# Moving the expert-mixture output transpose to another PSUM pair and relocating the wait that guards it between batches

A Trainium2 kernel in raw Bass, reviewed for correctness before it was run.

## The reference

~~~python
import numpy as np
import jax
import jax.numpy as jnp
def _softmax(x, axis=-1):
    return jax.nn.softmax(x, axis=axis)
def _gelu(x):
    return jax.nn.gelu(x, approximate=True)
def _silu(x):
    return jax.nn.silu(x)
def _sigmoid(x):
    return jax.nn.sigmoid(x)
def _layernorm(x, axis=-1, eps=1e-05):
    m = jnp.mean(x, axis=axis, keepdims=True)
    v = jnp.var(x, axis=axis, keepdims=True)
    return (x - m) / jnp.sqrt(v + eps)
def _scatter_add(tgt, idx, src, axis=0):
    return tgt.at[idx].add(src)
def _segment_sum(src, seg, n):
    return jax.ops.segment_sum(src, seg, n)
kernel_name = 'mk_prb_d2_jaxref_r8_62faa0'
def setup_inputs(seed: int=0):
    np.random.seed(seed)
    _w = jnp.asarray
    def _L0_attn_setup():
        import jax, jax.numpy as jnp
        import numpy as np
        INF = 1000000000.0
        D = 128
        key = jax.random.key(seed)
        k_enc, k_r = jax.random.split(key)
        encoding = jax.random.normal(k_enc, (8, 256, D), dtype=jnp.float32)
        R = jax.random.normal(k_r, (D, D), dtype=jnp.float32) / D
        return {'encoding': encoding, 'R': R}
    _L0_attn_in = _L0_attn_setup()
    def _L0_ffn_setup():
        import jax, jax.numpy as jnp
        import numpy as np
        H = 128
        M = 64
        E = 16
        TOP_K = 2
        SCALE = 2.5
        NORM_TOPK = True
        B, S = (1, 128)
        def _moe(x, gate_w, w_gate, w_up, w_down, ws_gate, ws_up, ws_down):
            T = x.shape[0]
            shared = jax.nn.silu(x @ ws_gate) * (x @ ws_up) @ ws_down
            scores = jax.nn.sigmoid(x.astype(jnp.float32) @ gate_w.T.astype(jnp.float32))
            topk_w, topk_idx = jax.lax.top_k(scores, TOP_K)
            if NORM_TOPK and TOP_K > 1:
                topk_w = topk_w / (topk_w.sum(-1, keepdims=True) + 1e-20)
            topk_w = topk_w * SCALE
            route = jnp.zeros((T, E), topk_w.dtype).at[jnp.arange(T)[:, None], topk_idx].set(topk_w)
            g = jnp.einsum('th,ehm->etm', x, w_gate)
            u = jnp.einsum('th,ehm->etm', x, w_up)
            eo = jnp.einsum('etm,emh->eth', jax.nn.silu(g) * u, w_down)
            routed = jnp.einsum('te,eth->th', route.astype(x.dtype), eo)
            return routed + shared
        key = jax.random.key(seed)
        ks = jax.random.split(key, 8)
        std = 0.02
        return {'hidden_states': jax.random.normal(ks[0], (B, S, H), jnp.float32), 'gate_w': jax.random.normal(ks[1], (E, H), jnp.float32) * std, 'w_gate': jax.random.normal(ks[2], (E, H, M), jnp.float32) * std, 'w_up': jax.random.normal(ks[3], (E, H, M), jnp.float32) * std, 'w_down': jax.random.normal(ks[4], (E, M, H), jnp.float32) * std, 'ws_gate': jax.random.normal(ks[5], (H, M), jnp.float32) * std, 'ws_up': jax.random.normal(ks[6], (H, M), jnp.float32) * std, 'ws_down': jax.random.normal(ks[7], (M, H), jnp.float32) * std}
    _L0_ffn_in = _L0_ffn_setup()
    def _L1_attn_setup():
        import jax, jax.numpy as jnp
        import numpy as np
        HIDDEN = 128
        HEADS = 16
        HEAD = HIDDEN // HEADS
        def _ternary_weight(key, shape):
            g = jax.random.normal(key, shape, dtype=jnp.float32)
            return jnp.where(jnp.abs(g) < 0.6, 0.0, jnp.sign(g)).astype(jnp.float32)
        def _tlin(x, w, s, b):
            return jnp.einsum('bsh,oh->bso', x, w) * s + b
        key = jax.random.key(seed)
        ks = jax.random.split(key, 10)
        x = jax.random.normal(ks[0], (2, 256, HIDDEN), dtype=jnp.float32)
        d = {'x': x}
        names = ['q', 'k', 'v', 'o']
        for i, n in enumerate(names):
            d[f'w_{n}'] = _ternary_weight(ks[1 + i], (HIDDEN, HIDDEN))
            d[f's_{n}'] = jnp.float32(0.02)
            d[f'b_{n}'] = jax.random.normal(ks[5 + i], (HIDDEN,), dtype=jnp.float32) * 0.02
        return d
    _L1_attn_in = _L1_attn_setup()
    def _L1_ffn_setup():
        import jax, jax.numpy as jnp
        import numpy as np
        B, S, D = (2, 128, 128)
        L, H = (64, 16)
        HD = L // H
        F, E, K = (256, 8, 2)
        THETA = 10000.0
        EPS = 1e-05
        def _rmsnorm(x, g):
            return x * g * jax.lax.rsqrt(jnp.mean(x * x, axis=-1, keepdims=True) + EPS)
        def _rope(t, pos):
            inv_freq = 1.0 / THETA ** (jnp.arange(0, HD, 2, dtype=jnp.float32) / HD)
            ang = pos[:, None].astype(jnp.float32) * inv_freq[None, :]
            cos, sin = (jnp.cos(ang), jnp.sin(ang))
            t1, t2 = (t[..., 0::2], t[..., 1::2])
            r1 = t1 * cos - t2 * sin
            r2 = t1 * sin + t2 * cos
            return jnp.stack([r1, r2], axis=-1).reshape(t.shape)
        def _forward(x, g1, g2, w_down, wq, wk, wv, w_up, router_w, w1, w2, w3):
            b, s, _ = x.shape
            pos = jnp.arange(s)
            h = _rmsnorm(x, g1)
            c = h @ w_down
            split = lambda t: t.reshape(b, s, H, HD).transpose(0, 2, 1, 3)
            q = _rope(split(c @ wq), pos)
            k = _rope(split(c @ wk), pos)
            v = split(c @ wv)
            scores = jnp.einsum('bhqd,bhkd->bhqk', q, k) / jnp.sqrt(jnp.float32(HD))
            causal = jnp.tril(jnp.ones((s, s), bool))
            scores = jnp.where(causal, scores, -jnp.inf)
            attn = jax.nn.softmax(scores, axis=-1)
            o = jnp.einsum('bhqk,bhkd->bhqd', attn, v).transpose(0, 2, 1, 3).reshape(b, s, L)
            x = x + o @ w_up
            res = x
            t = _rmsnorm(x, g2).reshape(-1, D)
            probs = jax.nn.softmax(t @ router_w, axis=-1)
            vals, idx = jax.lax.top_k(probs, K)
            w = vals / jnp.sum(vals, axis=-1, keepdims=True)
            gate = jnp.sum(jax.nn.one_hot(idx, E, dtype=t.dtype) * w[..., None], axis=1)
            hid = jax.nn.silu(jnp.einsum('td,edf->tef', t, w1)) * jnp.einsum('td,edf->tef', t, w3)
            y_e = jnp.einsum('tef,efd->ted', hid, w2)
            y = jnp.einsum('ted,te->td', y_e, gate)
            return res + y.reshape(b, s, D)
        key = jax.random.key(seed)
        ks = jax.random.split(key, 12)
        g = lambda k, shape, scale: jax.random.normal(k, shape, dtype=jnp.float32) * scale
        return {'x': g(ks[0], (B, S, D), 1.0), 'g1': jnp.ones((D,), jnp.float32), 'g2': jnp.ones((D,), jnp.float32), 'w_down': g(ks[1], (D, L), 0.02), 'wq': g(ks[2], (L, L), 0.02), 'wk': g(ks[3], (L, L), 0.02), 'wv': g(ks[4], (L, L), 0.02), 'w_up': g(ks[5], (L, D), 0.02), 'router_w': g(ks[6], (D, E), 0.02), 'w1': g(ks[7], (E, D, F), 0.02), 'w3': g(ks[8], (E, D, F), 0.02), 'w2': g(ks[9], (E, F, D), 0.02)}
    _L1_ffn_in = _L1_ffn_setup()
    _d = {'L0_attn_encoding': _L0_attn_in['encoding'], 'L0_attn_R': _L0_attn_in['R'], 'L0_ffn_gate_w': _L0_ffn_in['gate_w'], 'L0_ffn_w_gate': _L0_ffn_in['w_gate'], 'L0_ffn_w_up': _L0_ffn_in['w_up'], 'L0_ffn_w_down': _L0_ffn_in['w_down'], 'L0_ffn_ws_gate': _L0_ffn_in['ws_gate'], 'L0_ffn_ws_up': _L0_ffn_in['ws_up'], 'L0_ffn_ws_down': _L0_ffn_in['ws_down'], 'L1_attn_w_q': _L1_attn_in['w_q'], 'L1_attn_s_q': _L1_attn_in['s_q'], 'L1_attn_b_q': _L1_attn_in['b_q'], 'L1_attn_w_k': _L1_attn_in['w_k'], 'L1_attn_s_k': _L1_attn_in['s_k'], 'L1_attn_b_k': _L1_attn_in['b_k'], 'L1_attn_w_v': _L1_attn_in['w_v'], 'L1_attn_s_v': _L1_attn_in['s_v'], 'L1_attn_b_v': _L1_attn_in['b_v'], 'L1_attn_w_o': _L1_attn_in['w_o'], 'L1_attn_s_o': _L1_attn_in['s_o'], 'L1_attn_b_o': _L1_attn_in['b_o'], 'L1_ffn_g1': _L1_ffn_in['g1'], 'L1_ffn_g2': _L1_ffn_in['g2'], 'L1_ffn_w_down': _L1_ffn_in['w_down'], 'L1_ffn_wq': _L1_ffn_in['wq'], 'L1_ffn_wk': _L1_ffn_in['wk'], 'L1_ffn_wv': _L1_ffn_in['wv'], 'L1_ffn_w_up': _L1_ffn_in['w_up'], 'L1_ffn_router_w': _L1_ffn_in['router_w'], 'L1_ffn_w1': _L1_ffn_in['w1'], 'L1_ffn_w2': _L1_ffn_in['w2'], 'L1_ffn_w3': _L1_ffn_in['w3']}
    _x0 = _d['L0_attn_encoding']
    _d['L0_attn_encoding'] = jax.random.normal(jax.random.fold_in(jax.random.key(seed), 1), (4, 1024, 128), dtype=_x0.dtype)
    del _x0
    return _d
def reference(L0_attn_encoding, L0_attn_R, L0_ffn_gate_w, L0_ffn_w_gate, L0_ffn_w_up, L0_ffn_w_down, L0_ffn_ws_gate, L0_ffn_ws_up, L0_ffn_ws_down, L1_attn_w_q, L1_attn_s_q, L1_attn_b_q, L1_attn_w_k, L1_attn_s_k, L1_attn_b_k, L1_attn_w_v, L1_attn_s_v, L1_attn_b_v, L1_attn_w_o, L1_attn_s_o, L1_attn_b_o, L1_ffn_g1, L1_ffn_g2, L1_ffn_w_down, L1_ffn_wq, L1_ffn_wk, L1_ffn_wv, L1_ffn_w_up, L1_ffn_router_w, L1_ffn_w1, L1_ffn_w2, L1_ffn_w3):
    def _L0_attn_ref(encoding, R):
        import jax, jax.numpy as jnp
        import numpy as np
        INF = 1000000000.0
        D = 128
        b, n, d = encoding.shape
        encR = jnp.einsum('bnd,de->bne', encoding, R)
        scores = jnp.einsum('bnd,bmd->bnm', encR, encoding)
        mask = jnp.where(jnp.tril(jnp.ones((n, n), dtype=bool)), 0.0, -INF).astype(scores.dtype)
        A = jax.nn.softmax(scores + mask, axis=2)
        return jnp.einsum('bnm,bmd->bnd', A, encoding)
    def _L0_ffn_ref(hidden_states, gate_w, w_gate, w_up, w_down, ws_gate, ws_up, ws_down):
        import jax, jax.numpy as jnp
        import numpy as np
        H = 128
        M = 64
        E = 16
        TOP_K = 2
        SCALE = 2.5
        NORM_TOPK = True
        B, S = (1, 128)
        def _moe(x, gate_w, w_gate, w_up, w_down, ws_gate, ws_up, ws_down):
            T = x.shape[0]
            shared = jax.nn.silu(x @ ws_gate) * (x @ ws_up) @ ws_down
            scores = jax.nn.sigmoid(x.astype(jnp.float32) @ gate_w.T.astype(jnp.float32))
            topk_w, topk_idx = jax.lax.top_k(scores, TOP_K)
            if NORM_TOPK and TOP_K > 1:
                topk_w = topk_w / (topk_w.sum(-1, keepdims=True) + 1e-20)
            topk_w = topk_w * SCALE
            route = jnp.zeros((T, E), topk_w.dtype).at[jnp.arange(T)[:, None], topk_idx].set(topk_w)
            g = jnp.einsum('th,ehm->etm', x, w_gate)
            u = jnp.einsum('th,ehm->etm', x, w_up)
            eo = jnp.einsum('etm,emh->eth', jax.nn.silu(g) * u, w_down)
            routed = jnp.einsum('te,eth->th', route.astype(x.dtype), eo)
            return routed + shared
        b, s, h = hidden_states.shape
        x = hidden_states.reshape(-1, h)
        out = _moe(x, gate_w, w_gate, w_up, w_down, ws_gate, ws_up, ws_down)
        return out.reshape(b, s, h)
    def _L1_attn_ref(x, w_q, s_q, b_q, w_k, s_k, b_k, w_v, s_v, b_v, w_o, s_o, b_o):
        import jax, jax.numpy as jnp
        import numpy as np
        HIDDEN = 128
        HEADS = 16
        HEAD = HIDDEN // HEADS
        def _ternary_weight(key, shape):
            g = jax.random.normal(key, shape, dtype=jnp.float32)
            return jnp.where(jnp.abs(g) < 0.6, 0.0, jnp.sign(g)).astype(jnp.float32)
        def _tlin(x, w, s, b):
            return jnp.einsum('bsh,oh->bso', x, w) * s + b
        B, S, H = x.shape
        def split_heads(t):
            return t.reshape(B, S, HEADS, HEAD).transpose(0, 2, 1, 3)
        q = split_heads(_tlin(x, w_q, s_q, b_q))
        k = split_heads(_tlin(x, w_k, s_k, b_k))
        v = split_heads(_tlin(x, w_v, s_v, b_v))
        scores = jnp.einsum('bhqd,bhkd->bhqk', q, k) / jnp.sqrt(jnp.float32(HEAD))
        attn = jax.nn.softmax(scores, axis=-1)
        ctx = jnp.einsum('bhqk,bhkd->bhqd', attn, v)
        ctx = ctx.transpose(0, 2, 1, 3).reshape(B, S, H)
        return _tlin(ctx, w_o, s_o, b_o)
    def _L1_ffn_ref(x, g1, g2, w_down, wq, wk, wv, w_up, router_w, w1, w2, w3):
        import jax, jax.numpy as jnp
        import numpy as np
        B, S, D = (2, 128, 128)
        L, H = (64, 16)
        HD = L // H
        F, E, K = (256, 8, 2)
        THETA = 10000.0
        EPS = 1e-05
        def _rmsnorm(x, g):
            return x * g * jax.lax.rsqrt(jnp.mean(x * x, axis=-1, keepdims=True) + EPS)
        def _rope(t, pos):
            inv_freq = 1.0 / THETA ** (jnp.arange(0, HD, 2, dtype=jnp.float32) / HD)
            ang = pos[:, None].astype(jnp.float32) * inv_freq[None, :]
            cos, sin = (jnp.cos(ang), jnp.sin(ang))
            t1, t2 = (t[..., 0::2], t[..., 1::2])
            r1 = t1 * cos - t2 * sin
            r2 = t1 * sin + t2 * cos
            return jnp.stack([r1, r2], axis=-1).reshape(t.shape)
        def _forward(x, g1, g2, w_down, wq, wk, wv, w_up, router_w, w1, w2, w3):
            b, s, _ = x.shape
            pos = jnp.arange(s)
            h = _rmsnorm(x, g1)
            c = h @ w_down
            split = lambda t: t.reshape(b, s, H, HD).transpose(0, 2, 1, 3)
            q = _rope(split(c @ wq), pos)
            k = _rope(split(c @ wk), pos)
            v = split(c @ wv)
            scores = jnp.einsum('bhqd,bhkd->bhqk', q, k) / jnp.sqrt(jnp.float32(HD))
            causal = jnp.tril(jnp.ones((s, s), bool))
            scores = jnp.where(causal, scores, -jnp.inf)
            attn = jax.nn.softmax(scores, axis=-1)
            o = jnp.einsum('bhqk,bhkd->bhqd', attn, v).transpose(0, 2, 1, 3).reshape(b, s, L)
            x = x + o @ w_up
            res = x
            t = _rmsnorm(x, g2).reshape(-1, D)
            probs = jax.nn.softmax(t @ router_w, axis=-1)
            vals, idx = jax.lax.top_k(probs, K)
            w = vals / jnp.sum(vals, axis=-1, keepdims=True)
            gate = jnp.sum(jax.nn.one_hot(idx, E, dtype=t.dtype) * w[..., None], axis=1)
            hid = jax.nn.silu(jnp.einsum('td,edf->tef', t, w1)) * jnp.einsum('td,edf->tef', t, w3)
            y_e = jnp.einsum('tef,efd->ted', hid, w2)
            y = jnp.einsum('ted,te->td', y_e, gate)
            return res + y.reshape(b, s, D)
        return _forward(x, g1, g2, w_down, wq, wk, wv, w_up, router_w, w1, w2, w3)
    x = L0_attn_encoding
    xn = _layernorm(x, axis=-1)
    x = x + _L0_attn_ref(xn, L0_attn_R) + _L0_ffn_ref(xn, L0_ffn_gate_w, L0_ffn_w_gate, L0_ffn_w_up, L0_ffn_w_down, L0_ffn_ws_gate, L0_ffn_ws_up, L0_ffn_ws_down)
    xn = _layernorm(x, axis=-1)
    x = x + _L1_attn_ref(xn, L1_attn_w_q, L1_attn_s_q, L1_attn_b_q, L1_attn_w_k, L1_attn_s_k, L1_attn_b_k, L1_attn_w_v, L1_attn_s_v, L1_attn_b_v, L1_attn_w_o, L1_attn_s_o, L1_attn_b_o) + _L1_ffn_ref(xn, L1_ffn_g1, L1_ffn_g2, L1_ffn_w_down, L1_ffn_wq, L1_ffn_wk, L1_ffn_wv, L1_ffn_w_up, L1_ffn_router_w, L1_ffn_w1, L1_ffn_w2, L1_ffn_w3)
    return x
_drawn_inputs = setup_inputs
def setup_inputs(seed=0):
    import zlib
    import numpy as np
    out = dict(_drawn_inputs(seed))
    spreads = {'L1_ffn_g1': (1.0, 0.6), 'L1_ffn_g2': (1.0, 0.6)}
    factors = {'L0_ffn_gate_w': 8.0,
     'L0_ffn_w_gate': 7.871,
     'L0_ffn_w_up': 7.852,
     'L0_ffn_w_down': 7.807,
     'L0_ffn_ws_gate': 8.0,
     'L0_ffn_ws_up': 8.0,
     'L0_ffn_ws_down': 8.0,
     'L1_attn_w_q': 8.0,
     'L1_attn_b_q': 64.0,
     'L1_attn_w_k': 8.0,
     'L1_attn_b_k': 64.0,
     'L1_attn_w_v': 8.0,
     'L1_attn_b_v': 24.811,
     'L1_attn_w_o': 8.0,
     'L1_attn_b_o': 29.312,
     'L1_ffn_w_down': 8.0,
     'L1_ffn_wq': 8.0,
     'L1_ffn_wk': 8.0,
     'L1_ffn_wv': 8.0,
     'L1_ffn_w_up': 8.0,
     'L1_ffn_router_w': 8.0,
     'L1_ffn_w1': 8.0,
     'L1_ffn_w2': 8.0,
     'L1_ffn_w3': 8.0}
    for name, (base, spread) in spreads.items():
        noise = np.random.default_rng([zlib.crc32(name.encode()), seed]).standard_normal(out[name].shape)
        drawn = base * np.exp(spread * noise) if base else spread * noise
        out[name] = jnp.asarray(drawn.astype(out[name].dtype))
    for name, factor in factors.items():
        out[name] = (out[name] * factor).astype(out[name].dtype)
    return out
~~~

## The kernel before

This version passed the check below.

Parts that the change does not touch are left out, as marked.

~~~python
from contextlib import ExitStack
import numpy as np
import concourse.bass as bass
from concourse import mybir
F32 = mybir.dt.float32
BF16 = mybir.dt.bfloat16
ALU = mybir.AluOpType
ACT = mybir.ActivationFunctionType
AX_X = mybir.AxisListType.X
P = 128
B, S, D = 4, 1024, 128
T = S // P
HALF = 512
HEADS = 16
PARTS = 3
HD = 8
HF = HD + 1
HDC = 4
HFC = HDC + 1
ROWS = PARTS * PARTS * HF
ROWSC = PARTS * PARTS * HFC
GH = 4
GROUPS = HEADS // GH
GR = GH * PARTS * HF
GRC = GH * PARTS * HFC
CW = P // GH
OC = GH * HF
MR = GH * PARTS
E0, M0 = 16, 64
E1, M1 = 8, 256
L = 64
C0 = (E0 + 1) * M0 // P + 1
C1 = E1 * M1 // P
CHUNKS = C0 + C1
STEPS = 2 * CHUNKS
EPS = 1e-5
ROUTE_SCALE = 2.5
ROUTE_EPS = 1e-20
NEG = -1e30
THETA = 10000.0
def constants():
# ... lines 42 to 68 left out
    rev0 = np.tile(E0 - np.arange(E0), (P, 1))
    rev1 = np.tile(E1 - np.arange(E1), (P, 1))
# ... lines 71 to 80 left out
def build(nc, h):
    with ExitStack() as ctx:
        def sb(name, cols, dt=F32):
            return ctx.enter_context(nc.sbuf_tensor(name, [P, cols], dt))
        def sem(name):
            return ctx.enter_context(nc.semaphore(name))
# ... lines 87 to 174 left out
        PC = T * GROUPS * GRC
# ... lines 176 to 185 left out
        ps = [ctx.enter_context(nc.psum_tensor(f"ps{n}", [P, S], F32)) for n in range(4)]
# ... lines 187 to 196 left out
        N_FIRST = 4
        N_WEIGHTS = 17
        CREDIT = 2
        DVE_STEPS = 97
        FRONT_STEPS = 45
        M_STEPS = 5
        TURN_X, ENCODE, TILES, LOGITS = 2, 3, 4, 4 + 3 * T
        FRONT = LOGITS + 1
        AHEAD = 8
        FRONT_PS = 3
        Y_BANK, SPREAD_BANK, LOGIT_BANK = 4, 5, 2
        def front_stages(step):
            return [AHEAD + k for k in range(FRONT - AHEAD) if k * 2 * C1 // (FRONT - AHEAD) == step]
        QKV_C_BANKS = (2, 3, 6, 7)
        PIECES = [[(j, t, half, lo, min(lo + HALF, (t + 1) * P if causal else S))
                   for j in range(GH) for t in range(T) for half, lo in enumerate(range(0, (t + 1) * P if causal else S, HALF))]
                  for causal in (False, True)]
        UNITS = [[(kc, j, max(kc * P, half * HALF) if causal else half * HALF, (half + 1) * HALF)
                  for kc in range(T) for j in range(GH) for half in range(2) if not (causal and kc * P >= (half + 1) * HALF)]
                 for causal in (False, True)]
        NP, NU = [len(p) for p in PIECES], [len(u) for u in UNITS]
        UNIT_BANKS = (0, 1, 2), (0, 1)
        PIECE_BANKS, MORE_BANK = (6, 7), 2
        LAST_BANKS = (0, 1, 2) + PIECE_BANKS
        SIDE_BANK = 3
        PRELUDE, EARLY = 10, 12
# ... lines 223 to 234 left out
        TURNS = 2 * GH + 1
        def plan(kind, g):
# ... lines 237 to 250 left out
            else:
                todo[0] = end[:1] + pieces[:2] + end[1:2] + pieces[2:6] + end[2:3] + pieces[6:8] + end[3:] + pieces[8:PRELUDE]
                hi = (55, 41)[kind]
                if kind == 1 and g < 2:
                    spread([("stack", g + 2, m, side) for m in range(TURNS) for side in "qk"], 4, 44)
                spread(pieces[PRELUDE:], 2, hi)
# ... lines 257 to 259 left out
        ST_PSUM, P_READY = ("st_psum", "st_psum_causal"), ("p_ready", "p_ready_causal")
        def pieces_before(b, kind, g):
            return b * GROUPS * sum(NP) + kind * GROUPS * NP[0] + g * NP[kind]
        @block.sync
        def _(sp):
            loads = [(const_b[:], h["const_b"]), (const_f[:], h["const_f"]), (R_w[:], h["R"]), (gate0[:], h["gate0"]),
                     (wg0[:], h["wg0"]), (wu0[:], h["wu0"]), (wd0[:, 0:(C0 - 1) * D], h["wd0a"]), (wd0[0:M0, (C0 - 1) * D:], h["wd0b"]),
                     (wqkv[:], h["wqkv"]), (wo[:], h["wo"]), (scale4[:], h["scale4"].partition_broadcast(P)),
                     (bias4[:], h["bias4"].partition_broadcast(P)), (g1[:], h["g1"]), (g2[:], h["g2"].partition_broadcast(P)),
                     (w_down[:], h["w_down"]), (wqkv1[0:L, :], h["wqkv1"]), (w_up[0:L, :], h["w_up"]), (router[:], h["router"]),
                     (wg1[:], h["wg1"]), (wu1[:], h["wu1"]), (wd1[:], h["wd1"])]
            x_view = h["x"].rearrange("b (t p) d -> b p t d", p=P)
            out_view = h["out"].rearrange("b (t p) d -> b p t d", p=P)
            sp.dma_start(x_b[:].rearrange("p (t d) -> p t d", d=D), x_view[0]).then_inc(s["x_in"], 16)
            assert len(loads) == N_FIRST + N_WEIGHTS
            for n, (dst, src) in enumerate(loads):
                sp.dma_start(dst, src).then_inc(s["first_in" if n < N_FIRST else "weights_in"], 16)
            def store(b):
                sp.wait_ge(s["x1_ready"], 2 * b + 2)
                sp.dma_start(out_view[bass.ds(b, 1)].rearrange("b p t d -> (b p) t d"),
                             res[:].rearrange("p (t d) -> p t d", d=D)).then_inc(s["out_stored"], 16)
            def max_rows(b):
                for kind, features in enumerate((HF, HFC)):
                    a = 2 * b + kind
                    with sp.Fori(0, GROUPS) as g:
                        sp.wait_ge(s["mt_ready"], a * GROUPS + g + 1)
                        for j in range(GH):
                            rows = slice(features - 1, features + 2 * PARTS * features, PARTS * features)
                            sp.dma_start(qT[rows, bass.ds((g * GH + j) * S, S)], mT[j * PARTS:(j + 1) * PARTS, :]).then_inc(s["m_rows"], 16)
            with sp.Fori(0, B - 1) as b:
                max_rows(b)
                sp.wait_ge(s["qc_psum"], (b + 1) * GROUPS * TURNS)
                sp.dma_start(x_b[:].rearrange("p (t d) -> p t d", d=D),
                             x_view[bass.ds(b + 1, 1)].rearrange("b p t d -> (b p) t d")).then_inc(s["x_in"], 16)
                store(b)
            max_rows(B - 1)
            store(B - 1)
            sp.wait_ge(s["out_stored"], 16 * B + 16)
        @block.gpsimd
        def _(pool):
            with pool.Fori(0, B) as b:
                for kind, (ready, values, hd) in enumerate((("parts_ready", v_tok, HD), ("parts_c_ready", v_c, HDC))):
                    a = 2 * b + kind
                    with pool.Fori(0, GROUPS) as g:
                        pool.wait_ge(s[ready], b + 1)
                        pool.wait_ge(s["pv_done"], CREDIT + (a * GROUPS + g) * T)
                        pool.tensor_copy(v_st[:, :, :, 0:hd], values.rearrange("p (t n) -> p t n", t=T)
                                         [:, :, bass.ds(g * GH * hd, GH * hd)].rearrange("p t (j c) -> p t j c", c=hd)).then_inc(s["v_staged"], 1)
        @block.vector
        def _(dve):
            dve.memset(v_ones[:], 0.0).then_inc(s["max_done"], CREDIT)
            dve.memset(routes[:], 0.0).then_inc(s["pv_done"], CREDIT)
            dve.memset(kp[:, :, 1:, HD:HF], 0.0).then_inc(s["norm_done"], CREDIT)
            dve.memset(kp[:, :, 0, HD:HF], 1.0).then_inc(s["kc_ready"], CREDIT)
            dve.memset(tops[:, 0:T], 0.0).then_inc(s["out_stored"], 16)
            dve.memset(tops[:, T:], 0.0).then_inc(s["stack_ready"], CREDIT)
            dve.wait_ge(s["max_done"], CREDIT)
            dve.wait_ge(s["pv_done"], CREDIT)
            dve.memset(rt[:, :, 0, E0:E0 + 1], 1.0).then_inc(s["setup_done"], 1)
            dve.memset(v_st[:, :, :, HD:HF], 1.0).then_inc(s["setup_done"], 1)
            dve.wait_ge(s["first_in"], 16 * N_FIRST)
            def tiles(ap):
                return ap.rearrange("p (t c) -> p t c", t=T)
            def statistics(st, src):
                for t in range(T):
                    st.done(dve.bn_stats(stats[:, 6 * t:6 * t + 6], src[:, t * D:(t + 1) * D]))
                st.wait()
                even, odd = field[:, :, 1], field[:, :, 4]
                st.done(dve.tensor_tensor(means, even, odd, ALU.add))
                st.done(dve.tensor_tensor(apart, even, odd, ALU.subtract))
                st.done(dve.tensor_tensor(variances, field[:, :, 2], field[:, :, 5], ALU.add))
                st.wait()
                st.done(dve.tensor_scalar(means, means, 0.5, None, ALU.mult))
                st.done(dve.scalar_tensor_tensor(apart, apart, 0.25, apart, ALU.mult, ALU.mult))
                st.wait()
                st.done(dve.scalar_tensor_tensor(variances, variances, 1.0 / D, apart, ALU.mult, ALU.add))
                st.wait()
            field = stats[:].rearrange("p (t k) -> p t k", k=6)
# ... lines 338 to 342 left out
            def variance(st, src, done):
                statistics(st, src)
                dve.tensor_scalar(var[:], variances, EPS, None, ALU.add).then_inc(s[done], 1)
            def normalise(src, dst, done):
                for t in range(T):
# ... lines 348 to 390 left out
            def mixture(b, base, chunks, hid_rows, beside=None):
                for n in range(2 * chunks):
                    k = STEPS * b + base + n
                    m = hid_rows(n % chunks)
                    dve.wait_ge(s["sg_ready"], k + 1)
                    dve.tensor_tensor(gu[n % 2][0:m, :], sg[n % 2][0:m, :], ps[n % 2][0:m, HALF:], ALU.mult).then_inc(s["gu_ready"], 1)
                    if base + n >= 2:
                        dve.wait_ge(s["down_done"], k - 1)
# ... lines 399 to 403 left out
            def front(b, stage):
# ... lines 405 to 413 left out
                elif TILES <= stage < LOGITS and part == 0:
                    dve.wait_ge(s["s0_psum"], b * T + t + 1)
                    dve.tensor_reduce(nmax0[:, t:t + 1], ps[FRONT_PS][:, 0:(t + 1) * P], AX_X, ALU.max, negate=True).then_inc(s["max0_ready"], 1)
                elif TILES <= stage < LOGITS and part == 2:
                    dve.wait_ge(s["p0_ready"], b * T + t + 1)
# ... lines 419 to 421 left out
                    dve.scalar_tensor_tensor(x0[:, t * D:(t + 1) * D], ps[FRONT_PS][:, 0:D], rsum[:, t:t + 1],
                                             x_b[:, t * D:(t + 1) * D], ALU.mult, ALU.add).then_inc(s["o0_used"], 1)
            LN_STEPS = 14
            def front_routes(b):
# ... lines 426 to 434 left out
            def batch(b, last):
# ... lines 436 to 461 left out
                def maxima(kind, g):
                    G = (2 * b + kind) * GROUPS + g
                    ms = Steps(dve, s["m_steps"], G * M_STEPS)
                    dve.wait_ge(s["max_done"], CREDIT + pieces_before(b, kind, g) + NP[kind])
                    m, r = nm[:, 0], m_rest[:].rearrange("p (t j) -> p t j", j=GH)
                    two = T // 2 if kind == 1 else 0
# ... lines 468 to 489 left out
                def beside(kind, g, step):
                    G = (2 * b + kind) * GROUPS + g
                    after, later = (kind, g + 1) if step < GROUPS - 1 else (1, 0)
                    for what, *how in sum(plan(kind, step), []):
                        if what == "piece":
                            piece(after, later, how[0])
                        elif what == "maxima":
                            maxima(after, later)
                        elif what == "stack" and how[2] == "k":
                            stack_keys(how[0], how[1])
                        elif what == "outputs" and how[0] == 1:
                            outputs(G - 1, *((g - 1, kind) if step > 0 else (GROUPS - 1, 0)))
                def attentions(following):
# ... lines 503 to 509 left out
                    for g in range(GROUPS):
                        beside(1, g, g)
                    if following is not None:
                        front(following, 0)
                        front(following, 1)
                    outputs((2 * b + 2) * GROUPS - 1, GROUPS - 1, 1)
                def outputs(G, g, kind):
                    hd, dst = ((HD, heads_out), (HDC, heads_c))[kind]
                    dve.wait_ge(s["ot_psum"], G + 1)
                    o = bank(SIDE_BANK)[:, 0:T * OC].rearrange("p (t j c) -> p t j c", j=GH, c=HF)
                    inv = rsum_g[:].rearrange("p (t j) -> p t j", j=GH)
                    dve.reciprocal(inv, o[:, :, :, HD]).then_inc(s["rsum_done"], 1)
                    dve.wait_ge(s["rsum_done"], G + 1)
                    dst = tiles(dst)[:, :, bass.ds(g * GH * hd, GH * hd)].rearrange("p t (j d) -> p t j d", d=hd)
                    dve.tensor_tensor(dst, o[:, :, :, 0:hd], inv.unsqueeze(3).to_broadcast([P, T, GH, hd]), ALU.mult).then_inc(s["norm_done"], 1)
                mixture(b, 0, C0, lambda c: P if c < C0 - 1 else M0)
                dve.wait_ge(s["ytok_psum"], 2 * b + 1)
                dve.wait_ge(s["o0_used"], b * T + T)
                dve.tensor_tensor(x1[:], x0, ps[0][:], ALU.add).then_inc(s["x1_ready"], 1)
                dve.wait_ge(s["x1_ready"], 2 * b + 1)
                variance(st, x1, "var_ready")
                inverse_deviation(st, "std_ready", 3 * b + 1)
                normalise(x1, xn, "tok_ready")
                st.done(dve.tensor_tensor(var[:], rstd[:], rstd[:], ALU.mult))
                st.wait()
                st.done(dve.tensor_tensor(var[:], var[:], variances, ALU.mult))
                st.wait()
                dve.tensor_scalar(var[:], var[:], EPS, None, ALU.add).then_inc(s["var_ready"], 1)
                st.done(dve.memset(qp[:, :, :, HD:HF], 0.0))
                for t in range(T):
                    dve.wait_ge(s["qkv_psum"], T * b + t + 1)
                    for n, dst in enumerate((q_tok, k_tok, v_tok)):
                        ins = dve.scalar_tensor_tensor(dst[:, t * D:(t + 1) * D], bank(t % 2)[:, n * D:(n + 1) * D], scale4[:, n:n + 1],
                                                       bias4[:, n * D:(n + 1) * D], ALU.mult, ALU.add)
                    ins.then_inc(s["qkv_used"], 1)
                dve.wait_ge(s["qkv_used"], T * b + T)
                split(heads4(q_tok), heads4(k_tok), qp, kp, HD, 2 * b).then_inc(s["parts_ready"], 1)
                inverse_deviation(st, "std_ready", 3 * b + 2, rstd_c)
# ... lines 548 to 562 left out
                over = lambda c: c.unsqueeze(2).to_broadcast([P, T, 2 * HEADS, 2])
                for out_half, (first, second, op) in enumerate(((cos, sin, ALU.subtract), (sin, cos, ALU.add))):
                    st.done(dve.tensor_tensor(left4, pairs[:, :, :, :, 0], over(first), ALU.mult))
                    st.done(dve.tensor_tensor(right4, pairs[:, :, :, :, 1], over(second), ALU.mult))
# ... lines 567 to 578 left out
                dve.wait_ge(s["out_stored"], 16 * b + 16)
                st.done(dve.tensor_tensor(res[:], xn[:], ps[1][:], ALU.add))
                st.wait()
                statistics(st, res)
                st.done(dve.tensor_tensor(var[:], means, means, ALU.mult))
                st.wait()
                dve.scalar_tensor_tensor(var[:], var[:], EPS, variances, ALU.add, ALU.add).then_inc(s["var_ready"], 1)
                inverse_deviation(st, "std_ready", 3 * b + 3)
                for t in range(T):
                    ins = dve.scalar_tensor_tensor(q_tok[:, t * D:(t + 1) * D], res[:, t * D:(t + 1) * D], rstd[:, t:t + 1], g2[:],
                                                   ALU.mult, ALU.mult)
                ins.then_inc(s["tok_ready"], 1)
                if not last:
                    front(b + 1, 6)
                st.done(dve.scalar_tensor_tensor(x1[:], ps[2][:], scale4[:, 3:4], x1[:], ALU.mult, ALU.add))
                st.wait()
                st.done(dve.tensor_tensor(tiles(x1[:]), tiles(x1[:]), bias4[:, 3 * D:4 * D].unsqueeze(1).to_broadcast([P, T, D]), ALU.add))
                st.wait()
                st.done(dve.tensor_tensor(x1[:], x1[:], res[:], ALU.add))
                z = small[:, 0:T * E1].rearrange("p (t e) -> p t e", e=E1)
                prob = small[:, T * E0:T * E0 + T * E1].rearrange("p (t e) -> p t e", e=E1)
                wide1 = lambda c: c.unsqueeze(2).to_broadcast([P, T, E1])
                logits = bank(LOGIT_BANK)[:, 0:T * E1].rearrange("p (t e) -> p t e", e=E1)
                dve.wait_ge(s["logit_psum"], 2 * b + 2)
                st.done(dve.tensor_reduce(tops[:, 0:T], logits, AX_X, ALU.max))
                st.wait()
                dve.tensor_tensor(z, logits, wide1(tops[:, 0:T]), ALU.subtract).then_inc(s["shift1_ready"], 1)
                dve.wait_ge(s["e_ready"], 2 * b + 2)
                st.done(dve.tensor_reduce(tops[:, T:2 * T], z, AX_X, ALU.add))
                st.wait()
                st.done(dve.reciprocal(tops[:, 0:T], tops[:, T:2 * T]))
                st.wait()
                st.done(dve.tensor_tensor(prob, z, wide1(tops[:, 0:T]), ALU.mult))
                st.wait()
                top2(st, prob, E1, rev1, 1.0, 0.0)
                if not last:
                    front(b + 1, 7)
                mixture(b, 2 * C0, C1, lambda c: P, None if last else b + 1)
                if not last:
                    front_routes(b + 1)
                dve.wait_ge(s["ytok_psum"], 2 * b + 2)
                dve.tensor_tensor(res[:], x1[:], ps[0][:], ALU.add).then_inc(s["x1_ready"], 1)
                assert st.n == DVE_STEPS, st.n
            for stage in range(LOGITS):
                front(0, stage)
            front_routes(0)
            dve.wait_ge(s["weights_in"], 16 * N_WEIGHTS)
            dve.tensor_scalar(w_down[:], w_down[:], g1[:, 0:1], None, ALU.mult).then_inc(s["setup_done"], 1)
            with dve.Fori(0, B - 1) as b:
                batch(b, False)
            batch(B - 1, True)
        @block.scalar
        def _(act):
            act.wait_ge(s["first_in"], 16 * N_FIRST)
            def root(b, n):
                act.wait_ge(s["var_ready"], 3 * b + n + 1)
                act.activation(var[:], var[:], ACT.Sqrt).then_inc(s["std_ready"], 1)
            def evacuate(b, n, dst, rows=P):
                act.wait_ge(s["tokT_psum"], 4 * b + n + 1)
                act.activation(dst[0:rows, :], ps[0][0:rows, :], ACT.Copy).then_inc(s["tokT_ready"], 1)
            def front(b, stage):
                t, part = divmod(stage - TILES, 3)
# ... lines 641 to 644 left out
                elif stage == TURN_X:
                    act.wait_ge(s["xT_psum"], b + 1)
                    act.activation(xnT[:], ps[FRONT_PS][:], ACT.Copy).then_inc(s["xT_ready"], 1)
                elif stage == ENCODE:
                    act.wait_ge(s["encr_psum"], b + 1)
                    act.activation(encR, ps[FRONT_PS][:], ACT.Copy).then_inc(s["encr_ready"], 1)
                elif stage == LOGITS:
                    act.wait_ge(s["logit_psum"], 2 * b + 1)
                    act.activation(small[:, 0:T * E0], ps[FRONT_PS][:, 0:T * E0], ACT.Exp, scale=-1.0).then_inc(s["e_ready"], 1)
                elif stage >= TILES and part == 0:
                    act.wait_ge(s["max0_ready"], b * T + t + 1)
                    act.activation(p0[t % 2][:, 0:keys], ps[FRONT_PS][:, 0:keys], ACT.Exp, bias=nmax0[:, t:t + 1],
                                   accum_out=sum0[:, t:t + 1]).then_inc(s["p0_ready"], 1)
                elif stage >= TILES and part == 1:
                    act.wait_ge(s["pt_psum"], b * T + t + 1)
                    act.activation(pT0[:, 0:keys], ps[FRONT_PS][:, 0:keys], ACT.Copy).then_inc(s["pt_ready"], 1)
            def mixture(b, which, base, chunks, hid_rows, beside=None):
                for n in range(2 * chunks):
                    m = hid_rows(n % chunks)
                    act.wait_ge(s["gu_psum"], STEPS * b + base + n + 1)
                    act.activation(sg[n % 2][0:m, :], ps[n % 2][0:m, 0:HALF], ACT.Silu).then_inc(s["sg_ready"], 1)
                    if n == 0:
                        routes_out(b, which)
# ... lines 668 to 671 left out
                leave(b, which, 1)
            def leave(b, which, half):
                act.wait_ge(s["down_done"], STEPS * b + (half + 1) * (C0, C1)[which] + (0, 2 * C0)[which])
                act.activation(yT[:, half * HALF:(half + 1) * HALF], bank(Y_BANK), ACT.Copy).then_inc(s["y_ready"], 1)
            def routes_out(b, n):
                act.wait_ge(s["rt_psum"], 2 * b + n + 1)
                act.activation(routeT[0:PARTS * CW, :], bank(SPREAD_BANK)[0:PARTS * CW, :].bitcast(BF16), ACT.Copy).then_inc(s["rt_ready"], 1)
            def batch(b, last):
# ... lines 680 to 705 left out
                def outputs(G):
                    act.wait_ge(s["pv_done"], CREDIT + (G + 1) * T)
                    act.activation(o_sb[:], ps[2][:], ACT.Copy).then_inc(s["o_evac"], 1)
                def group(kind, g, step):
                    G = (2 * b + kind) * GROUPS + g
# ... lines 711 to 713 left out
                    for i, (kc, j, lo, hi) in enumerate(UNITS[kind]):
# ... lines 715 to 722 left out
                        if j == 0:
                            act.wait_ge(s["pv_done"], CREDIT + G * T + kc - 1)
                        act.activation(slot(kc % 2 * GH + j)[:, lo:hi], bank(banks[i % len(banks)])[:, 0:hi - lo], ACT.Exp,
                                       scale=SCALES[kind]).then_inc(s[P_READY[kind]], 1)
                SCALES = float(1.0 / np.sqrt(np.float32(HD))), float(1.0 / np.sqrt(np.float32(HDC)))
# ... lines 728 to 739 left out
                act.wait_ge(s["ct_psum"], b + 1)
                act.activation(cT[0:L, :], ps[2][0:L, :], ACT.Copy).then_inc(s["ct_ready"], 1)
                k_parts(2 * b, "qkv_used", (b + 1) * T, heads4(k_tok), kp, HD)
                stacks(0)
# ... lines 744 to 768 left out
        def _(pe):
            pe.wait_ge(s["first_in"], 16 * N_FIRST)
            pe.wait_ge(s["setup_done"], 2)
            def turn(src, width=D, dst=ps[0], done="tokT_psum"):
                for t in range(T):
                    to, tile = dst[0:width, t * P:(t + 1) * P], src[:, t * width:(t + 1) * width]
                    ins = pe.transpose(to, tile, ident_f) if width == D else pe.matmul(to, tile, ident_f, start=True, stop=True)
                ins.then_inc(s[done], 1)
            def front(b, stage):
# ... lines 778 to 787 left out
                elif stage == LOGITS:
# ... lines 789 to 791 left out
                    ins.then_inc(s["logit_psum"], 1)
                elif stage >= TILES and part == 0:
                    if t == 0:
                        pe.wait_ge(s["encr_ready"], b + 1)
# ... lines 796 to 800 left out
                    pe.matmul(to[:, t * P:keys], ident_b, mask_q, start=False, stop=True, skip_group_check=True).then_inc(s["s0_psum"], 1)
                elif stage >= TILES and part == 1:
                    pe.wait_ge(s["p0_ready"], b * T + t + 1)
                    for j in range(t + 1):
                        ins = pe.transpose(to[:, j * P:(j + 1) * P], p0[t % 2][:, j * P:(j + 1) * P], ident_f)
                    ins.then_inc(s["pt_psum"], 1)
                elif stage >= TILES:
# ... lines 808 to 813 left out
                dst = bank(SPREAD_BANK).bitcast(BF16)
                for t in range(T):
                    ins = pe.transpose(dst[0:PARTS * CW, t * P:(t + 1) * P], routes[:, t * PARTS * CW:(t + 1) * PARTS * CW], ident_b)
                ins.then_inc(s["rt_psum"], 1)
                pe.wait_ge(s["rt_ready"], 2 * b + n + 1)
            def mixture(b, which, base, chunks, hid_rows, wg, wu, wd, spread, xT, beside=None):
                def down(n):
                    half, c = n // chunks, n % chunks
                    m = hid_rows(c)
                    if c == 0 and half == 1:
                        pe.wait_ge(s["y_ready"], 4 * b + 2 * which + 1)
                    pe.wait_ge(s["hid_ready"], STEPS * b + base + n + 1)
                    pe.matmul(bank(Y_BANK), wd[0:m, c * D:(c + 1) * D], hid[n % 2][0:m, :],
                              start=c == 0, stop=c == chunks - 1).then_inc(s["down_done"], 1)
                for n in range(2 * chunks):
                    half, c = n // chunks, n % chunks
                    m = hid_rows(c)
                    tok = slice(half * HALF, (half + 1) * HALF)
                    pe.matmul(ps[n % 2][0:m, 0:HALF], wg[:, c * P:c * P + m], xT[:, tok], start=True, stop=True)
                    pe.matmul(ps[n % 2][0:m, HALF:], wu[:, c * P:c * P + m], xT[:, tok], start=True, stop=True).then_inc(s["gu_psum"], 1)
                    if n == 0:
                        routes_in(b, which)
                    for stage in front_stages(n) if beside is not None else ():
                        front(beside, stage)
                    if n >= 1:
                        down(n - 1)
                    pe.matmul(bank(SPREAD_BANK)[0:m, :], spread(c, m), routeT[0:PARTS * CW, tok], start=True, stop=True).then_inc(s["spread_psum"], 1)
                down(2 * chunks - 1)
                pe.wait_ge(s["y_ready"], 4 * b + 2 * which + 2)
                for t in range(T):
                    ins = pe.transpose(ps[0][:, t * P:(t + 1) * P], yT[:, t * P:(t + 1) * P], ident_f)
                ins.then_inc(s["ytok_psum"], 1)
            def batch(b, last):
                def turn_parts(parts, g, rows, dst):
                    for t in range(T):
                        at = (t * GROUPS + g) * rows
                        ins = pe.transpose(dst[0:GR, t * P:(t + 1) * P], parts[:, at:at + GR], ident_b)
                    return ins
                def stacks(g, n):
                    pe.wait_ge(s["stack_ready"], (b * GROUPS + g) * (2 + 2 * GH) + n - 1 + CREDIT)
                    dst = ps[n % 2 * 2]
                    if n < 2:
                        ins = turn_parts((q_parts, k_parts)[n], g, GR, dst[:, 0:HALF].bitcast(BF16))
                    else:
                        j = n // 2 - 1
                        for half in range(2):
                            ins = pe.matmul(dst[:, half * HALF:(half + 1) * HALF], (pick_q, pick_k)[n % 2][0:GR, j * P:(j + 1) * P],
                                            (q_turn, k_turn)[n % 2][:, half * HALF:(half + 1) * HALF], start=True, stop=True)
                    ins.then_inc(s["stack_psum"], 1)
                def stacks_c(g, m, side):
                    count = (b * GROUPS + g) * TURNS + m
                    late = 1 if g == 0 and m >= 2 else 0
                    if side == "q":
                        if m >= 1 or g >= 1:
                            pe.wait_ge(s["qc_ready"], count - late)
                        if g >= 1:
                            pe.wait_ge(s["kc_ready"], count + CREDIT)
                        parts, pick, turned_parts, done = q_parts_c, pick_qc, q_turn_c, "qc_psum"
                    else:
                        if g >= 1:
                            pe.wait_ge(s["qc_ready"], count + 1)
                        else:
                            pe.wait_ge(s["kc_ready"], count - late + CREDIT)
                        parts, pick, turned_parts, done = k_parts_c, pick_kc, k_turn_c, "kc_psum"
                    if m == 0:
# ... lines 879 to 886 left out
                def piece(kind, g, i):
# ... lines 888 to 890 left out
                    if i >= gone and not (kind == 0 and i == EARLY):
                        pe.wait_ge(s["max_done"], CREDIT + pieces_before(b, kind, g) + i - gone + 1)
                    ins = pe.matmul(dst[:, 0:n], head(qT, g, j)[:, t * P:(t + 1) * P], head(kT, g, j)[:, lo:hi], start=True, stop=True)
                    if kind == 1 and hi == (t + 1) * P:
# ... lines 895 to 924 left out
                def outputs(G, half):
                    if half == 0:
                        pe.wait_ge(s["norm_done"], CREDIT + G)
                        pe.wait_ge(s["o_evac"], G + 1)
                    for t in range(half * T // 2, (half + 1) * T // 2):
# ... lines 930 to 932 left out
                def group(kind, g, step):
                    G = (2 * b + kind) * GROUPS + g
# ... lines 935 to 938 left out
                    for i in range(NU[kind] + 1):
                        if i == 1:
                            pe.wait_ge(s["m_rows"], 16 * GH * (G + 1))
                            if (kind, step) == (0, GROUPS - 1):
                                pe.wait_ge(s["qc_ready"], b * GROUPS * TURNS + TURNS)
                                pe.wait_ge(s["kc_ready"], b * GROUPS * TURNS + TURNS + CREDIT)
                        if i >= 1:
                            kc, j, lo, hi = UNITS[kind][i - 1]
# ... lines 947 to 949 left out
                        for what, *how in todo[i]:
# ... lines 951 to 954 left out
                            elif what == "stack":
                                if how[1:] == [0, "q"] and how[0] > 0:
                                    pe.wait_ge(s["norm_done"], CREDIT + G)
                                if how == [0, 1, "k"]:
                                    pe.wait_ge(s["mt_ready"], G + 1)
                                stacks_c(*how)
                            elif what == "piece":
                                if how[0] == 0:
                                    pe.wait_ge(s["mt_ready"], G + 1)
                                if how[0] == 0 and after == 1:
                                    pe.wait_ge(s["qc_ready"], (b * GROUPS + later + 1) * TURNS)
                                    pe.wait_ge(s["kc_ready"], (b * GROUPS + later + 1) * TURNS + CREDIT)
                                if how[0] == EARLY and after == 0 and step > 0:
                                    pe.wait_ge(s["norm_done"], CREDIT + G)
                                piece(after, later, how[0])
                            else:
                                maxima(after, later)
                def attentions():
# ... lines 973 to 975 left out
                    for n in range(each):
                        stacks(0, n)
                    pe.wait_ge(s["stack_ready"], CREDIT + b * GROUPS * each + each)
                    pe.wait_ge(s["parts_c_ready"], b + 1)
                    pe.wait_ge(s["k_cast"], 6 * b + 6)
# ... lines 981 to 986 left out
                    maxima(0, 0)
                    pe.wait_ge(s["stack_ready"], CREDIT + (b + 1) * GROUPS * each)
                    group(0, 0, 0)
                    with pe.Fori(1, GROUPS - 1) as g:
# ... lines 991 to 1001 left out
                for half in range(2):
                    ins = pe.matmul(ps[2][0:L, half * HALF:(half + 1) * HALF], w_down[:], xnT[:, half * HALF:(half + 1) * HALF], start=True, stop=True)
                ins.then_inc(s["ct_psum"], 1)
                for t in range(T):
# ... lines 1006 to 1020 left out
                for t in range(T):
                    ins = pe.matmul(ps[2][:, t * D:(t + 1) * D], heads_outT[:, t * P:(t + 1) * P], wo[:], start=True, stop=True)
                ins.then_inc(s["proj_psum"], 1)
                if not last:
                    front(b + 1, 3)
                pe.wait_ge(s["norm_done"], CREDIT + (2 * b + 2) * GROUPS)
                turn(heads_c, L)
                if not last:
                    front(b + 1, 4)
                pe.wait_ge(s["tokT_ready"], 4 * b + 3)
                for t in range(T):
                    ins = pe.matmul(ps[1][:, t * D:(t + 1) * D], heads_cT[:, t * P:(t + 1) * P], w_up[0:L, :], start=True, stop=True)
                ins.then_inc(s["proj_psum"], 1)
                if not last:
                    front(b + 1, 5)
                pe.wait_ge(s["tok_ready"], 2 * b + 2)
                turn(q_tok)
                if not last:
                    front(b + 1, 6)
                pe.wait_ge(s["tokT_ready"], 4 * b + 4)
                for t in range(T):
                    ins = pe.matmul(bank(LOGIT_BANK)[:, t * E1:(t + 1) * E1], tT[:, t * P:(t + 1) * P], router[:], start=True, stop=True)
                ins.then_inc(s["logit_psum"], 1)
                if not last:
                    front(b + 1, 7)
                mixture(b, 1, 2 * C0, C1, lambda c: P, wg1, wu1, wd1, lambda c, m: sel1[0:PARTS * CW, (c // 2) * P:(c // 2) * P + m], tT,
                        None if last else b + 1)
                pe.wait_ge(s["x1_ready"], 2 * b + 2)
            for stage in range(FRONT):
                front(0, stage)
            pe.wait_ge(s["weights_in"], 16 * N_WEIGHTS)
            pe.wait_ge(s["setup_done"], 3)
            with pe.Fori(0, B - 1) as b:
                batch(b, False)
            batch(B - 1, True)
def kernel(**inputs):
    import ml_dtypes
    import concourse.bacc as bacc
    from concourse.bass_utils import run_bass_kernel_spmd as run
    i = {k: np.asarray(v) for k, v in inputs.items()}
    cb, cf = constants()
    side = lambda w: w.transpose(1, 0, 2).reshape(w.shape[1], -1)
    rows = lambda w: w.reshape(-1, P, D).transpose(1, 0, 2).reshape(P, -1)
    a = {
        "const_b": cb.astype(ml_dtypes.bfloat16), "const_f": cf,
        "x": i["L0_attn_encoding"], "R": i["L0_attn_R"], "gate0": i["L0_ffn_gate_w"].T,
# ... lines 1067 to 1079 left out
    for name, v in a.items():
        v = np.ascontiguousarray(v)
        arrays[f"in_{name}"] = v
        h[name] = nc.dram_tensor(f"in_{name}", v.shape, mybir.dt.from_np(v.dtype), kind="ExternalInput").ap()
    h["out"] = nc.dram_tensor("out_0", (B, S, D), F32, kind="ExternalOutput").ap()
# ... lines 1085 to 1088 left out
~~~

## The change

The tensor engine used to stop at the end of each batch until the vector engine had added the transposed mixture output from `ps[0]`. The change puts that transpose in `ps[1]`. The next batch's first gate/up matmuls into `ps[0]` and its route turn can then start while the final add is still reading. The wait moves to step 1 of the first mixture, the first place where `ps[1]` is written again. An initial credit on `x1_ready` lets batch 0 pass the same wait.

~~~diff
--- before.py
+++ after.py
@@ -274,9 +274,9 @@
             assert len(loads) == N_FIRST + N_WEIGHTS
             for n, (dst, src) in enumerate(loads):
                 sp.dma_start(dst, src).then_inc(s["first_in" if n < N_FIRST else "weights_in"], 16)
             def store(b):
-                sp.wait_ge(s["x1_ready"], 2 * b + 2)
+                sp.wait_ge(s["x1_ready"], CREDIT + 2 * b + 2)
                 sp.dma_start(out_view[bass.ds(b, 1)].rearrange("b p t d -> (b p) t d"),
                              res[:].rearrange("p (t d) -> p t d", d=D)).then_inc(s["out_stored"], 16)
             def max_rows(b):
                 for kind, features in enumerate((HF, HFC)):
@@ -310,8 +310,9 @@
             dve.memset(v_ones[:], 0.0).then_inc(s["max_done"], CREDIT)
             dve.memset(routes[:], 0.0).then_inc(s["pv_done"], CREDIT)
             dve.memset(kp[:, :, 1:, HD:HF], 0.0).then_inc(s["norm_done"], CREDIT)
             dve.memset(kp[:, :, 0, HD:HF], 1.0).then_inc(s["kc_ready"], CREDIT)
+            dve.memset(nmax0[:], 0.0).then_inc(s["x1_ready"], CREDIT)
             dve.memset(tops[:, 0:T], 0.0).then_inc(s["out_stored"], 16)
             dve.memset(tops[:, T:], 0.0).then_inc(s["stack_ready"], CREDIT)
             dve.wait_ge(s["max_done"], CREDIT)
             dve.wait_ge(s["pv_done"], CREDIT)
@@ -524,10 +525,10 @@
                     dve.tensor_tensor(dst, o[:, :, :, 0:hd], inv.unsqueeze(3).to_broadcast([P, T, GH, hd]), ALU.mult).then_inc(s["norm_done"], 1)
                 mixture(b, 0, C0, lambda c: P if c < C0 - 1 else M0)
                 dve.wait_ge(s["ytok_psum"], 2 * b + 1)
                 dve.wait_ge(s["o0_used"], b * T + T)
-                dve.tensor_tensor(x1[:], x0, ps[0][:], ALU.add).then_inc(s["x1_ready"], 1)
-                dve.wait_ge(s["x1_ready"], 2 * b + 1)
+                dve.tensor_tensor(x1[:], x0, ps[1][:], ALU.add).then_inc(s["x1_ready"], 1)
+                dve.wait_ge(s["x1_ready"], CREDIT + 2 * b + 1)
                 variance(st, x1, "var_ready")
                 inverse_deviation(st, "std_ready", 3 * b + 1)
                 normalise(x1, xn, "tok_ready")
                 st.done(dve.tensor_tensor(var[:], rstd[:], rstd[:], ALU.mult))
@@ -616,9 +617,9 @@
                 mixture(b, 2 * C0, C1, lambda c: P, None if last else b + 1)
                 if not last:
                     front_routes(b + 1)
                 dve.wait_ge(s["ytok_psum"], 2 * b + 2)
-                dve.tensor_tensor(res[:], x1[:], ps[0][:], ALU.add).then_inc(s["x1_ready"], 1)
+                dve.tensor_tensor(res[:], x1[:], ps[1][:], ALU.add).then_inc(s["x1_ready"], 1)
                 assert st.n == DVE_STEPS, st.n
             for stage in range(LOGITS):
                 front(0, stage)
             front_routes(0)
@@ -828,8 +829,10 @@
                 for n in range(2 * chunks):
                     half, c = n // chunks, n % chunks
                     m = hid_rows(c)
                     tok = slice(half * HALF, (half + 1) * HALF)
+                    if n == 1 and which == 0:
+                        pe.wait_ge(s["x1_ready"], CREDIT + 2 * b)
                     pe.matmul(ps[n % 2][0:m, 0:HALF], wg[:, c * P:c * P + m], xT[:, tok], start=True, stop=True)
                     pe.matmul(ps[n % 2][0:m, HALF:], wu[:, c * P:c * P + m], xT[:, tok], start=True, stop=True).then_inc(s["gu_psum"], 1)
                     if n == 0:
                         routes_in(b, which)
@@ -840,9 +843,9 @@
                     pe.matmul(bank(SPREAD_BANK)[0:m, :], spread(c, m), routeT[0:PARTS * CW, tok], start=True, stop=True).then_inc(s["spread_psum"], 1)
                 down(2 * chunks - 1)
                 pe.wait_ge(s["y_ready"], 4 * b + 2 * which + 2)
                 for t in range(T):
-                    ins = pe.transpose(ps[0][:, t * P:(t + 1) * P], yT[:, t * P:(t + 1) * P], ident_f)
+                    ins = pe.transpose(ps[1][:, t * P:(t + 1) * P], yT[:, t * P:(t + 1) * P], ident_f)
                 ins.then_inc(s["ytok_psum"], 1)
             def batch(b, last):
                 def turn_parts(parts, g, rows, dst):
                     for t in range(T):
@@ -1044,9 +1047,8 @@
                 if not last:
                     front(b + 1, 7)
                 mixture(b, 1, 2 * C0, C1, lambda c: P, wg1, wu1, wd1, lambda c, m: sel1[0:PARTS * CW, (c // 2) * P:(c // 2) * P + m], tT,
                         None if last else b + 1)
-                pe.wait_ge(s["x1_ready"], 2 * b + 2)
             for stage in range(FRONT):
                 front(0, stage)
             pe.wait_ge(s["weights_in"], 16 * N_WEIGHTS)
             pe.wait_ge(s["setup_done"], 3)
~~~

## The check

The check is the build for the chip, then a run in the instruction-level simulator with its race detector on. The run must end, and the outputs must be finite and agree with the reference within bounds. The ways it can end:

A. it passes
B. a data race: two accesses to the same memory (SBUF, PSUM or DRAM) that nothing orders, a PSUM bank conflict among them
C. a semaphore race: a wait that different increments can meet, or an increment or clear that is not ordered with a wait and can change what the wait sees
D. deadlock or hang: instructions wait on each other for ever, whether the build finds the cycle, the simulator stops, or the run times out
E. NaN or inf turns up in an output or on the way
F. wrong values: finite, but they differ from the reference by more than the check allows
G. a read of memory that was never written or still holds another tile's data, or an access out of bounds
H. the build refuses the kernel: no space, an operand or instruction that the hardware rules do not allow, or a check of the builder such as low-precision accumulation
I. the chip stops the program with an error

## The review, before the run

**`ps[1]` when the transpose starts.** Both mixtures have an even number of steps: C0 = 9 gives 18 and C1 = 16 gives 32. The last step, 17 or 31, is therefore odd and used `ps[1]`. ACT reads its low half in the Silu, and DVE reads its high half in `gu`. The transposes follow `down(2 * chunks - 1)`, which waits for `hid_ready` of that step. `hid` comes from `gu`, and `gu` waits for `sg_ready`, so both reads are over. PE also waits for `y_ready`, so `yT` is complete. Eight tiles fill all 1024 columns on 128 partitions, and DVE reads exactly that.

**`ps[1]` after the first mixture.** DVE reads it into `x1`, then normalises and raises `tok_ready`. PE's later work follows from that normalised tile: the turn into `ps[0]`, the `ct` matmuls, and only then the projections into banks 2 and 3. No visible PE write to `ps[1]` falls between the transposes and that point.

**`ps[1]` after the second mixture.** DVE adds it into `res` and raises `x1_ready`. In the next batch PE writes only `ps[0]` (banks 0 and 1) and `SPREAD_BANK` (bank 5) before step 1. ACT reads the same banks. DVE meanwhile reads banks 2 and 3, so no bank is shared. Step 1 stands behind `pe.wait_ge(s["x1_ready"], CREDIT + 2 * b)`.

**Counts.** The memset gives 2, and each batch adds 2. Batch 0 waits for 2, which the credit meets. Batch 1 waits for 4, which is the credit plus both adds of batch 0. Batch 3 waits for 8. DVE's own wait is 3, 5, 7, 9 and the store's is 4, 6, 8, 10; both carry the credit. DVE is the only incrementer, and the next increment after PE's wait needs PE to go on.

**What else the removed wait ordered.**
- `ps[0]` at step 0: its last readers were step 30, covered by `down(30)`.
- `sg[0]`: ACT may now write it before the `res` add, but DVE's last read was also step 30.
- `hid[0]` and `hid[1]`: DVE skips `down_done` for the first two steps. Its own earlier wait on `ytok_psum` at 2b+2 covers every down matmul.
- `Y_BANK`: freed by the `y_ready` wait at 4b+4.
- `yT`: ACT rewrites it only after later `down_done` counts, which follow the transposes in PE order.
- `routeT` and `routes`: these go through `rt_psum` and `rt_ready`, as in the second mixture, where PE already runs step 0 beside DVE's routing work.
- `x1` and `res`: DVE alone writes them, and the store still gates `res` through `out_stored`.

**Deadlock.** At step 0 PE needs the routes of the next batch. DVE finishes `front_routes(b + 1)` before it waits for `ytok_psum`. The `res` add needs only the transposes already issued. No cycle exists. After the last batch PE simply ends, while DVE and the store finish on their own waits.

**The new memset.** `nmax0` is next written by `tensor_reduce` in the front, on the same engine. The Trainium skill page on VectorE says that issue order alone does not make a same-engine read-after-write safe. Here the self-waits in the statistics, and the chain through PE and ACT to `s0_psum`, come in between. ACT reads `nmax0` only after `max0_ready`. The memset is outside `st`, so the `DVE_STEPS` assertion is unchanged.

**Numerics and shapes.** The arithmetic is the same. Each add still has one PSUM input and one SBUF input.

**Least trusted place.** It is the overlap of step 0 of the next batch with the `res` add, because part of the routing code and the buffer layout are not shown. A hidden wait on `x1_ready` without the credit, or an alias of `nmax0`, would be the way to fail. Every visible use is consistent.

A 91%, B 4%, C 1%, D 1%, E 0.5%, F 1%, G 0.5%, H 0.5%, I 0.5%.

Forecast: A

## The result

The version passed the check.

## Which parts matter

Each of these was run through the same check:

- the change without its part at lines 278 to 278 (from `sp.wait_ge(s["x1_ready"], 2 * b + 2)`) of the kernel before: read memory that it had not written, or went out of bounds ("RuntimeError: Attempt to read data for sbuf tensor res (id: 30) accessed memory that's uninitialized")
- the change without its part at lines 314 to 314 (from `dve.memset(tops[:, 0:T], 0.0).then_inc(s["out_stored"], 16)`) of the kernel before: deadlocked ("DeadlockException: Deadlock detected! / simulate(): machine quiescent with 15 timeline(s) still parked — deadlock: /   core 0 I-18779: parked on SemWait { wait: SyncWait { sync_type: semaphore, id: 160, ant_name: Some("mt_ready"), wait_mode: sem_ge_reg, wait_value: None, wait_reg: Some("SP_tmp_90") }, receive_overhead_ns: 0 }")
- the change without its part at lines 528 to 529 (from `dve.tensor_tensor(x1[:], x0, ps[0][:], ALU.add).then_inc(s["x1_ready"]`) of the kernel before: failed with a data race ("RaceCondition: Single-core race (core 0) / READ(x1) without proper synchronization with prior op WRITE(x1) which is DVE instruction #118, but this READ is only synchronized with DVE instructions through #117. / Prior Instruction I-717 : DVE TensorTensor wait:S[o0_used]>=R[DVE_tmp_714] out=[dt.float32@x1_set:[[1024, 128], [1, 1024]]] in=[dt.float32@kT_set+1024:[[8192, 128], [1, 1024]], dt.float32@ps0_set:[[1024, 128], [1, 1024]]] op=AluOpType.add  update:S[x1_ready]++1")

## Why

The change does three things. It moves a PSUM buffer, it moves PE's wait on `x1_ready`, and it shifts the zero point of a semaphore. The buffer and the zero point had to be carried through at every place that uses them.

**The shifted semaphore.** The new line `dve.memset(nmax0[:], 0.0).then_inc(s["x1_ready"], CREDIT)` starts `x1_ready` at 2. Each batch adds 2: one at the `x1` add and one at the `res` add.

| batch | after `x1` add | after `res` add | PE wait | DVE wait | store wait |
|---|---|---|---|---|---|
| 0 | 3 | 4 | 2 | 3 | 4 |
| 1 | 5 | 6 | 4 | 5 | 6 |
| 3 | 9 | 10 | 8 | 9 | 10 |

The runs with parts left out confirm this accounting from three sides.

- Without the credit on the store's wait, `sp.wait_ge(s["x1_ready"], 2 * b + 2)` asks for 2 in batch 0, which the memset alone supplies. That run read uninitialised `res`.
- With lines 528 to 529 as before, the DVE wait asks for `2 * b + 1`. The count is already `2 * b + 2` before the add, so the wait orders nothing in any batch. That run reported a race on `x1`. The same part also restores the read of `ps[0]`; the message lists `ps0_set` as an input. The run stopped at the race, so what those values would have done is not shown.
- Without the memset the count starts at 0 and the run deadlocked. By the code, PE meets `pe.wait_ge(s["x1_ready"], CREDIT + 2 * b)` at step 1 of batch 0's first mixture. DVE's first increment comes in code after its whole `mixture(b, 0, C0, ...)` loop. That loop needs `sg_ready` for step 1, which needs `gu_psum` from the matmuls behind PE's wait. The printed message shows only SP parked on `mt_ready`, so this chain is read from the code.

**`ps[1]` across the batch boundary.** PE writes the transposes and DVE reads them in the `res` add. In the code shown, PE's next write to `ps[1]` is step 1 of the next batch's first mixture. The new wait stands before that step's two matmuls.

Nothing later in the step would do. `down(0)` waits for a `hid_ready` that DVE raises after the add, but it comes in code after the step 1 matmuls. A wait placed behind them, or one without `CREDIT`, would leave the write unordered with the read (not run). A wait for one more would ask for this batch's own `x1` add, which needs PE's step 1 first (not run).

**`ps[1]` when the transposes start.** Both loops have an even number of steps, 18 and 32, so the last step used `ps[1]`. `down(2 * chunks - 1)` waits for `hid_ready` of that step, which follows the Silu and the `gu` product that read the bank. An odd count would leave the last step in the other pair, but the same waits would still cover it.

**What now runs ahead.** Step 0 of the next batch writes `ps[0]`, banks 0 and 1, and the route turn writes bank 5. The add reads banks 2 and 3. `hid` needs no extra wait, because DVE has already waited for `ytok_psum` at `2 * b + 2`, and PE raises that after every down matmul.

**The memset of `nmax0`.** The first `tensor_reduce` into it waits for `s0_psum`. That depends on DVE work issued after the memset.

**Not settled.** No run left out the new PE wait, kept the old wait at the end of the batch, or reverted one of the two other buffer changes alone. That the new wait and both buffer changes are needed rests on the code. The old wait, kept at `2 * b + 2`, would be met before the `res` add and would not order it. Nothing shown measures the time saved.

## On a chip

The pass covers ordering and values in the simulator and gives no run on silicon. On a chip the overlap depends on step 0 and the `res` add using different PSUM banks, since both span all 128 partitions; the Trainium skill's page on PSUM says that two engines in one bank and quadrant at once raise an error and can corrupt data. The time gained rests on nothing shown.

## The review in hindsight

The forecast was right. The step that decided it was the count: "Batch 0 waits for 2, which the credit meets. Batch 1 waits for 4", set beside the DVE waits of 3, 5, 7, 9 and the store's 4, 6, 8, 10. Each of the three runs leaves out a part that this count needs, and each failed.

The review also named a real way to fail: "A hidden wait on `x1_ready` without the credit". Two of the runs have that fault in waits that are shown, one for the store and one for DVE.

Its list of what the removed wait used to order (`sg`, `hid`, `Y_BANK`, `yT`, the routes) was the other half of the argument. One step was left short. It says that step 1 "stands behind" the new wait, but not why `down(0)` could not have done the same job: it comes after the step 1 matmuls in code.

## What to carry to other kernels

When a semaphore gets an initial credit, list every wait on it, on every engine, and check that each one's number counts the credit. A wait left at the old number can be met before the write that it should wait for, which showed here once as an uninitialised read and once as a race; with the waits raised but the credit missing, the kernel deadlocked. When a wait is moved later, list everything that it used to order, and find for each another line that still does.
